# Handling of the `consts` semaphore in the GpSimd gather loops of the edge pass and of the scatter edge pass

A Trainium2 kernel in raw Bass, reviewed for correctness before it was run.

## The reference

~~~python
import numpy as np
import jax
import jax.numpy as jnp
def _softmax(x, axis=-1):
    return jax.nn.softmax(x, axis=axis)
def _gelu(x):
    return jax.nn.gelu(x, approximate=True)
def _silu(x):
    return jax.nn.silu(x)
def _sigmoid(x):
    return jax.nn.sigmoid(x)
def _layernorm(x, axis=-1, eps=1e-05):
    m = jnp.mean(x, axis=axis, keepdims=True)
    v = jnp.var(x, axis=axis, keepdims=True)
    return (x - m) / jnp.sqrt(v + eps)
def _scatter_add(tgt, idx, src, axis=0):
    return tgt.at[idx].add(src)
def _segment_sum(src, seg, n):
    return jax.ops.segment_sum(src, seg, n)
kernel_name = 'mk_gnn_preln_d4_gnn_r8_3448a7'
def setup_inputs(seed: int=0):
    np.random.seed(seed)
    _w = jnp.asarray
    def _rec_inputs():
        import jax
        import jax.numpy as jnp
        _gk = jax.random.key(seed)
        x = 0.4998 + 0.2887 * jax.random.normal(jax.random.fold_in(_gk, 1), (12500, 16), jnp.float32)
        _s = jax.random.randint(jax.random.fold_in(_gk, 2), (200000,), 0, 12500, jnp.int32)
        _d = jax.random.randint(jax.random.fold_in(_gk, 3), (200000,), 0, 12500, jnp.int32)
        _loop = jnp.arange(12500, dtype=jnp.int32)
        src = jnp.concatenate([_s, _d, _loop])
        dst = jnp.concatenate([_d, _s, _loop])
        _o = jnp.argsort(dst, stable=True)
        src = src[_o]
        dst = dst[_o]
        edge_attr_16 = -0.00010739 + 0.99994 * jax.random.normal(jax.random.fold_in(_gk, 12), (412500, 16), jnp.float32)
        edge_attr_6 = jax.random.uniform(jax.random.fold_in(_gk, 13), (412500, 6), jnp.float32, 0.0, 1)
        edge_attr_8 = -5.3897e-05 + 0.999841 * jax.random.normal(jax.random.fold_in(_gk, 14), (412500, 8), jnp.float32)
        edge_type_90 = jax.random.randint(jax.random.fold_in(_gk, 16), (412500,), 0, 90, jnp.int32)
        edge_weight = jax.random.uniform(jax.random.fold_in(_gk, 17), (412500,), jnp.float32, 0.0, 1)
        node_vec1 = -0.00472126 + 0.997171 * jax.random.normal(jax.random.fold_in(_gk, 18), (12500, 1), jnp.float32)
        return (x, src, dst, edge_attr_16, edge_attr_6, edge_attr_8, edge_type_90, edge_weight, node_vec1)
    x, src, dst, edge_attr_16, edge_attr_6, edge_attr_8, edge_type_90, edge_weight, node_vec1 = _rec_inputs()
    def _L0_gnn_setup():
        import jax, jax.numpy as jnp
        import numpy as np
        N_NODES = 12500
        key = jax.random.key(seed)
        k1, k2, k3, k4 = jax.random.split(key, 4)
        E = 400000
        D = 16
        x = jax.random.uniform(k1, (N_NODES, D), dtype=jnp.float32)
        edge_index = jax.random.randint(k2, (2, E), 0, N_NODES, dtype=jnp.int64)
        edge_probs = jax.random.uniform(k3, (E,), dtype=jnp.float32)
        weight = jnp.ones((D,), dtype=jnp.float32)
        self_loop_weight = jnp.asarray(0.1, dtype=jnp.float32)
        return {'x': x, 'edge_index': edge_index, 'edge_probs': edge_probs, 'weight': weight, 'self_loop_weight': self_loop_weight}
    _L0_gnn_all = _L0_gnn_setup()
    _L0_gnn_in = {k: v for k, v in _L0_gnn_all.items() if k in ('weight', 'self_loop_weight')}
    del _L0_gnn_all
    def _L1_gnn_setup():
        import jax, jax.numpy as jnp
        import numpy as np
        N_NODES = 12500
        N_EDGES = 400000
        D_NODE = 16
        D_EDGE = 8
        D_HIDDEN = 16
        key = jax.random.key(seed)
        ks = jax.random.split(key, 8)
        node_features = jax.random.normal(ks[0], (N_NODES, D_NODE), dtype=jnp.float32)
        edge_attr_e3nn = jax.random.normal(ks[1], (N_EDGES, D_EDGE), dtype=jnp.float32)
        node_attr_scalar_raw = jax.random.normal(ks[2], (N_NODES, 1), dtype=jnp.float32)
        W_msg_tp = jax.random.normal(ks[3], (D_NODE, D_EDGE, D_HIDDEN), dtype=jnp.float32)
        W_msg_lin = jax.random.normal(ks[4], (D_HIDDEN, D_HIDDEN), dtype=jnp.float32)
        W_upd_tp = jax.random.normal(ks[5], (D_NODE, D_HIDDEN, D_HIDDEN), dtype=jnp.float32)
        W_upd_lin = jax.random.normal(ks[6], (D_HIDDEN, D_NODE), dtype=jnp.float32)
        edge_index = jax.random.randint(ks[7], (2, N_EDGES), 0, N_NODES, dtype=jnp.int64)
        return {'node_features': node_features, 'edge_attr_e3nn': edge_attr_e3nn, 'node_attr_scalar_raw': node_attr_scalar_raw, 'W_msg_tp': W_msg_tp, 'W_msg_lin': W_msg_lin, 'W_upd_tp': W_upd_tp, 'W_upd_lin': W_upd_lin, 'edge_index': edge_index}
    _L1_gnn_all = _L1_gnn_setup()
    _L1_gnn_in = {k: v for k, v in _L1_gnn_all.items() if k in ('W_msg_tp', 'W_msg_lin', 'W_upd_tp', 'W_upd_lin')}
    del _L1_gnn_all
    def _L2_gnn_setup():
        import jax, jax.numpy as jnp
        import numpy as np
        N, E, IN, OUT, R, B = (6250, 100000, 16, 16, 90, 30)
        key = jax.random.key(seed)
        ks = jax.random.split(key, 9)
        h = jax.random.normal(ks[0], (N, IN), dtype=jnp.float32)
        he = jax.random.normal(ks[1], (E, IN), dtype=jnp.float32)
        Ws = jax.random.normal(ks[2], (OUT, IN), dtype=jnp.float32) * 0.1
        Wa = jax.random.normal(ks[3], (1, 3 * OUT), dtype=jnp.float32) * 0.1
        weight = jax.random.normal(ks[4], (B, IN, OUT), dtype=jnp.float32) * 0.1
        w_comp = jax.random.normal(ks[5], (R, B), dtype=jnp.float32) * 0.1
        src = jax.random.randint(ks[6], (E,), 0, N)
        dst = jax.random.randint(ks[7], (E,), 0, N)
        rel_type = jax.random.randint(ks[8], (E,), 0, R)
        return {'h': h, 'he': he, 'Ws': Ws, 'Wa': Wa, 'weight': weight, 'w_comp': w_comp, 'src': src, 'dst': dst, 'rel_type': rel_type}
    _L2_gnn_all = _L2_gnn_setup()
    _L2_gnn_in = {k: v for k, v in _L2_gnn_all.items() if k in ('Ws', 'Wa', 'weight', 'w_comp')}
    del _L2_gnn_all
    def _L3_gnn_setup():
        import jax, jax.numpy as jnp
        import numpy as np
        LATENT = 16
        KDIM = 128
        EDIM = 6
        DEPTH = 4
        N_NODES = 6250
        N_EDGES = 100000
        def _kernel_net(edge_attr, kW1, kb1, kW2, kb2, kW3, kb3):
            h = jax.nn.gelu(edge_attr @ kW1 + kb1)
            h = jax.nn.gelu(h @ kW2 + kb2)
            return h @ kW3 + kb3
        key = jax.random.key(seed)
        ks = jax.random.split(key, 12)
        inp = {'nodes': jax.random.normal(ks[0], (N_NODES, LATENT), dtype=jnp.float32), 'edge_index': jax.random.randint(ks[1], (2, N_EDGES), 0, N_NODES, dtype=jnp.int64), 'edge_attr': jax.random.uniform(ks[2], (N_EDGES, EDIM), dtype=jnp.float32), 'kW1': jax.random.normal(ks[3], (EDIM, KDIM), dtype=jnp.float32) / np.sqrt(EDIM), 'kb1': jnp.zeros((KDIM,), dtype=jnp.float32), 'kW2': jax.random.normal(ks[4], (KDIM, KDIM), dtype=jnp.float32) / np.sqrt(KDIM), 'kb2': jnp.zeros((KDIM,), dtype=jnp.float32), 'kW3': jax.random.normal(ks[5], (KDIM, LATENT * LATENT), dtype=jnp.float32) / np.sqrt(KDIM), 'kb3': jnp.zeros((LATENT * LATENT,), dtype=jnp.float32), 'root_W': jax.random.normal(ks[6], (DEPTH, LATENT, LATENT), dtype=jnp.float32) / np.sqrt(LATENT), 'root_b': jnp.zeros((DEPTH, LATENT), dtype=jnp.float32)}
        return inp
    _L3_gnn_all = _L3_gnn_setup()
    _L3_gnn_in = {k: v for k, v in _L3_gnn_all.items() if k in ('kW1', 'kb1', 'kW2', 'kb2', 'kW3', 'kb3', 'root_W', 'root_b')}
    del _L3_gnn_all
    return {'x': x, 'src': src, 'dst': dst, 'edge_attr_16': edge_attr_16, 'edge_attr_6': edge_attr_6, 'edge_attr_8': edge_attr_8, 'edge_type_90': edge_type_90, 'edge_weight': edge_weight, 'node_vec1': node_vec1, 'L0_gnn_weight': _L0_gnn_in['weight'], 'L0_gnn_self_loop_weight': _L0_gnn_in['self_loop_weight'], 'L1_gnn_W_msg_tp': _L1_gnn_in['W_msg_tp'], 'L1_gnn_W_msg_lin': _L1_gnn_in['W_msg_lin'], 'L1_gnn_W_upd_tp': _L1_gnn_in['W_upd_tp'], 'L1_gnn_W_upd_lin': _L1_gnn_in['W_upd_lin'], 'L2_gnn_Ws': _L2_gnn_in['Ws'], 'L2_gnn_Wa': _L2_gnn_in['Wa'], 'L2_gnn_weight': _L2_gnn_in['weight'], 'L2_gnn_w_comp': _L2_gnn_in['w_comp'], 'L3_gnn_kW1': _L3_gnn_in['kW1'], 'L3_gnn_kb1': _L3_gnn_in['kb1'], 'L3_gnn_kW2': _L3_gnn_in['kW2'], 'L3_gnn_kb2': _L3_gnn_in['kb2'], 'L3_gnn_kW3': _L3_gnn_in['kW3'], 'L3_gnn_kb3': _L3_gnn_in['kb3'], 'L3_gnn_root_W': _L3_gnn_in['root_W'], 'L3_gnn_root_b': _L3_gnn_in['root_b']}
def reference(x, src, dst, edge_attr_16, edge_attr_6, edge_attr_8, edge_type_90, edge_weight, node_vec1, L0_gnn_weight, L0_gnn_self_loop_weight, L1_gnn_W_msg_tp, L1_gnn_W_msg_lin, L1_gnn_W_upd_tp, L1_gnn_W_upd_lin, L2_gnn_Ws, L2_gnn_Wa, L2_gnn_weight, L2_gnn_w_comp, L3_gnn_kW1, L3_gnn_kb1, L3_gnn_kW2, L3_gnn_kb2, L3_gnn_kW3, L3_gnn_kb3, L3_gnn_root_W, L3_gnn_root_b):
    import jax
    import jax.numpy as jnp
    def _L0_gnn_ref(x, edge_index, edge_probs, weight, self_loop_weight):
        import jax, jax.numpy as jnp
        import numpy as np
        N_NODES = 12500
        src = edge_index[0]
        dst = edge_index[1]
        messages = x[src] * edge_probs[:, None] * weight
        out = jax.ops.segment_sum(messages, dst, num_segments=N_NODES)
        out = out + x * self_loop_weight
        return jnp.clip(x + out, 0.0, 1.0)
    def _L1_gnn_ref(node_features, edge_attr_e3nn, node_attr_scalar_raw, W_msg_tp, W_msg_lin, W_upd_tp, W_upd_lin, edge_index):
        import jax, jax.numpy as jnp
        import numpy as np
        N_NODES = 12500
        N_EDGES = 400000
        D_NODE = 16
        D_EDGE = 8
        D_HIDDEN = 16
        n_nodes = node_features.shape[0]
        row = edge_index[0]
        col = edge_index[1]
        norm_msg_tp = 1.0 / np.float32(np.sqrt(D_NODE * D_EDGE))
        norm_upd_tp = 1.0 / np.float32(np.sqrt(D_NODE * D_HIDDEN))
        norm_lin = 1.0 / np.float32(np.sqrt(D_HIDDEN))
        x_j = node_features[col]
        m = jnp.einsum('ei,ej,ijh->eh', x_j, edge_attr_e3nn, W_msg_tp) * norm_msg_tp
        m = jax.nn.silu(m)
        m = m @ W_msg_lin * norm_lin
        agg = jax.ops.segment_sum(m, row, num_segments=n_nodes)
        u = jnp.einsum('ni,nh,ihk->nk', node_features, agg, W_upd_tp) * norm_upd_tp
        u = jax.nn.silu(u)
        u = u @ W_upd_lin * norm_lin
        return node_features + u
    def _L2_gnn_ref(h, he, Ws, Wa, weight, w_comp, src, dst, rel_type):
        import jax, jax.numpy as jnp
        import numpy as np
        N, E, IN, OUT, R, B = (6250, 100000, 16, 16, 90, 30)
        n_nodes, in_dim = h.shape
        num_bases, _, out_dim = weight.shape
        num_rels = w_comp.shape[0]
        V = weight.reshape(in_dim, num_bases, out_dim)
        W_rel = jnp.matmul(w_comp, V).reshape(num_rels, in_dim, out_dim)
        h_src = h[src]
        z_src = h_src @ Ws.T
        z_dst = h[dst] @ Ws.T
        z_e = he @ Ws.T
        e = jnp.concatenate([z_src, z_e, z_dst], axis=1) @ Wa.T
        msg = jnp.einsum('ei,eio->eo', h_src, W_rel[rel_type]) * e
        h_out = jax.ops.segment_sum(msg, dst, num_segments=n_nodes)
        return h_out
    def _L3_gnn_ref(nodes, edge_attr, kW1, kb1, kW2, kb2, kW3, kb3, root_W, root_b, edge_index):
        import jax, jax.numpy as jnp
        import numpy as np
        LATENT = 16
        KDIM = 128
        EDIM = 6
        DEPTH = 4
        N_NODES = 6250
        N_EDGES = 100000
        def _kernel_net(edge_attr, kW1, kb1, kW2, kb2, kW3, kb3):
            h = jax.nn.gelu(edge_attr @ kW1 + kb1)
            h = jax.nn.gelu(h @ kW2 + kb2)
            return h @ kW3 + kb3
        src, dst = (edge_index[0], edge_index[1])
        n = nodes.shape[0]
        w = _kernel_net(edge_attr, kW1, kb1, kW2, kb2, kW3, kb3).reshape(-1, LATENT, LATENT)
        deg = jax.ops.segment_sum(jnp.ones((src.shape[0],), nodes.dtype), dst, num_segments=n)
        inv_deg = jnp.where(deg > 0, 1.0 / jnp.maximum(deg, 1.0), 0.0)[:, None]
        for i in range(DEPTH):
            msg = jnp.einsum('ei,eio->eo', nodes[src], w)
            agg = jax.ops.segment_sum(msg, dst, num_segments=n)
            agg = agg * inv_deg
            nodes = jax.nn.gelu(agg + nodes @ root_W[i] + root_b[i])
        return nodes
    edge_index = jnp.stack([src, dst])
    h = jnp.maximum(_layernorm(x, axis=-1), 0.0)
    x = x + _L0_gnn_ref(h, edge_index, edge_weight, L0_gnn_weight, L0_gnn_self_loop_weight)
    h = jnp.maximum(_layernorm(x, axis=-1), 0.0)
    x = x + _L1_gnn_ref(h, edge_attr_8, node_vec1, L1_gnn_W_msg_tp, L1_gnn_W_msg_lin, L1_gnn_W_upd_tp, L1_gnn_W_upd_lin, edge_index)
    h = jnp.maximum(_layernorm(x, axis=-1), 0.0)
    x = x + _L2_gnn_ref(h, edge_attr_16, L2_gnn_Ws, L2_gnn_Wa, L2_gnn_weight, L2_gnn_w_comp, src, dst, edge_type_90)
    h = jnp.maximum(_layernorm(x, axis=-1), 0.0)
    x = x + _L3_gnn_ref(h, edge_attr_6, L3_gnn_kW1, L3_gnn_kb1, L3_gnn_kW2, L3_gnn_kb2, L3_gnn_kW3, L3_gnn_kb3, L3_gnn_root_W, L3_gnn_root_b, edge_index)
    return x
_drawn_inputs = setup_inputs
def setup_inputs(seed=0):
    import zlib
    import numpy as np
    out = dict(_drawn_inputs(seed))
    spreads = {'L0_gnn_weight': (1.0, 0.2),
     'L3_gnn_kb1': (0.0, 0.1),
     'L3_gnn_kb2': (0.0, 0.1),
     'L3_gnn_kb3': (0.0, 0.1),
     'L3_gnn_root_b': (0.0, 0.1)}
    factors = {}
    for name, (base, spread) in spreads.items():
        noise = np.random.default_rng([zlib.crc32(name.encode()), seed]).standard_normal(out[name].shape)
        drawn = base * np.exp(spread * noise) if base else spread * noise
        out[name] = jnp.asarray(drawn.astype(out[name].dtype))
    for name, factor in factors.items():
        out[name] = (out[name] * factor).astype(out[name].dtype)
    return out
~~~

## The kernel before

This version passed the check below.

Parts that the change does not touch are left out, as marked.

~~~python
from contextlib import ExitStack, contextmanager
import numpy as np
import concourse.bass as bass
from concourse import mybir
F32 = mybir.dt.float32
I32 = mybir.dt.int32
BF16 = mybir.dt.bfloat16
F16 = mybir.dt.float16
ALU = mybir.AluOpType
ACT = mybir.ActivationFunctionType
AX = mybir.AxisListType.X
P = 128
N = 12500
E = 412500
D = 16
NQ = -(-N // P)
NP_ = P * NQ
C = 16
G = 4
GROUPS = C // G
HALVES = 2
T = -(-E // (P * C * HALVES)) * C * HALVES
EP = P * T
TURNS = T // (C * HALVES)
DD = D * D
CE = C * P
GE = G * P
RELS = 90
BASES = 30
KDIM = 128
EDIM = 6
EDGE8 = 8
DEPTH = 4
LN_EPS = 1e-5
OWNERS = P // D
RANGE = NP_ // OWNERS
BANK = 4
RCOLS = RANGE // BANK
BLOCKS = -(-NQ // 8)
# ... lines 40 to 49 left out
def phase(nc, *names):
    sems = [nc.alloc_semaphore(unique(nc, n)) for n in names]
# ... lines 52 to 61 left out
def build(nc, a, out):
    with ExitStack() as ctx:
        def sb(name, shape, dt=F32, where=ctx):
            return where.enter_context(nc.sbuf_tensor(unique(nc, name), shape, dt))
        def ps(name, shape, where, dt=F32):
            return where.enter_context(nc.psum_tensor(unique(nc, name), shape, dt))
        def dram(name, shape, dt=F32):
            return nc.dram_tensor(name, shape, dt).ap()
# ... lines 70 to 114 left out
        SB = dict(locals())
# ... lines 116 to 142 left out
def constants(nc, a, SB):
# ... lines 144 to 167 left out
    with ExitStack() as ctx:
        ii = ctx.enter_context(nc.sbuf_tensor(unique(nc, "iota_i32"), [P, RANGE], I32))
        with phase(nc, "zeroed", "loaded", "iota_made", "dve_step") as (block, zeroed, loaded, iota_made, dve_step):
            @block.gpsimd
            def _(pool):
                pool.iota(ii[:, :], pattern=[[1, RANGE]], base=0, channel_multiplier=0).then_inc(iota_made, 1)
                pool.wait_ge(dve_step, 3)
                pool.iota(ii[:, 0:1], pattern=[[0, 1]], base=0, channel_multiplier=1).then_inc(iota_made, 1)
            @block.sync
            def _(sp):
# ... lines 178 to 214 left out
def destinations(nc, a, SB):
    cont, contz, joins = SB["cont"], SB["contz"], SB["joins"]
    with ExitStack() as ctx:
        ti = ctx.enter_context(nc.sbuf_tensor(unique(nc, "ends_i32"), [P, T], I32))
        si = ctx.enter_context(nc.sbuf_tensor(unique(nc, "starts_i32"), [P, T], I32))
        tf = ctx.enter_context(nc.sbuf_tensor(unique(nc, "ends_f32"), [P, T], F32))
        small = ctx.enter_context(nc.sbuf_tensor(unique(nc, "ends_small"), [P, 4], F32))
        diag = ctx.enter_context(nc.sbuf_tensor(unique(nc, "first_diag"), [P, P], F32))
        ones = ctx.enter_context(nc.sbuf_tensor(unique(nc, "first_ones"), [P, P], F32))
        first_row = ctx.enter_context(nc.psum_tensor(unique(nc, "first_row"), [P, P], F32))
# ... lines 225 to 260 left out
def relation_weights(nc, a, SB):
    with ExitStack() as ctx:
        basis = ctx.enter_context(nc.sbuf_tensor(unique(nc, "basis"), [BASES, D, D], F32))
        comp = ctx.enter_context(nc.sbuf_tensor(unique(nc, "comp"), [BASES, RELS], F32))
        made = ctx.enter_context(nc.sbuf_tensor(unique(nc, "rel_made"), [RELS, D, D], F32))
        back = ctx.enter_context(nc.sbuf_tensor(unique(nc, "rel_back"), [RELS, D, D], F32))
        ws = ctx.enter_context(nc.sbuf_tensor(unique(nc, "ws"), [D, D], F32))
        wa = ctx.enter_context(nc.sbuf_tensor(unique(nc, "wa"), [D, 3], F32))
        war = ctx.enter_context(nc.sbuf_tensor(unique(nc, "wa_rep"), [D, 3, P], F32))
        p_rel = ctx.enter_context(nc.psum_tensor(unique(nc, "p_rel"), [RELS, DD], F32))
        p_vec = ctx.enter_context(nc.psum_tensor(unique(nc, "p_vec"), [P, 3 * D], F32))
# ... lines 272 to 321 left out
def store_table(nc, rows, table):
    with phase(nc, "stored") as (block, stored):
        @block.sync
        def _(sp):
            sp.dma_start(table.rearrange("(p q) f -> p (q f)", p=P), rows[:, :]).then_inc(stored, 16)
            sp.wait_ge(stored, 16)
def gather_chunk(pool, dst, width, table, idx, done):
    for j in range(C):
        pool.indirect_dma_start(
            out=dst[:, j * width:(j + 1) * width], out_offset=None, in_=table,
            in_offset=bass.IndirectOffsetOnAxis(ap=idx[:, j:j + 1], axis=0)).then_inc(done, 16)
def edge_pass(nc, a, SB, kind, table):
    W = 16 if kind == "weighted" else 32
    F = 32 if kind == "relational" else 16
    sums = SB["sums32"] if F == 32 else SB["sums16"]
    sums_v = sums[0:EP, :].rearrange("(p t) f -> p (t f)", p=P)
    cont, contz = SB["cont"], SB["contz"]
    tail = SB["agg"]
    with ExitStack() as ctx:
        def sb(name, shape, dt=F32):
            return ctx.enter_context(nc.sbuf_tensor(unique(nc, name), shape, dt))
        def ps(name, shape):
            return ctx.enter_context(nc.psum_tensor(unique(nc, name), shape, F32))
        idx = sb("idx", [P, HALVES, C], I32)
        got = sb("got", [P, HALVES, C * W])
        msg = sb("msg", [P, HALVES, F, C])
        mask = sb("mask", [P, HALVES, F, C])
        run = sb("run", [P, HALVES, F, C])
        outb = sb("outb", [P, HALVES, C, F])
        if kind == "weighted":
            attr = sb("attr", [P, HALVES, C])
            dstb = sb("dstb", [P, HALVES, C])
            hist = ps("hist", [P, NQ])
        if kind != "weighted":
            prod = sb("prod", [P, 2, G * DD])
            wmat = [ps(f"wmat{k}", [P, G * DD]) for k in range(2)]
        if kind == "relational":
            types = sb("types", [RELS, HALVES, CE], I32)
            onehot = sb("onehot", [RELS, HALVES, CE])
            attr = sb("attr", [P, HALVES, C * D])
            eprod = sb("eprod", [P, C * D])
            esum = sb("esum", [P, C])
            emix = sb("emix", [P, C])
        if kind == "kernel_net":
            attr = sb("attr", [EDIM, HALVES, CE])
            h1p = [ps(f"h1p{k}", [P, GE]) for k in range(2)]
            h2p = [ps(f"h2p{k}", [P, GE]) for k in range(2)]
            h1 = sb("h1", [KDIM, 2, GE])
            h2 = sb("h2", [KDIM, 2, GE])
        if kind == "weighted":
            keys_i = sb("keys_i", [P, HALVES, C], I32)
            hp = sb("hp", [P, C], F32)
            hq = sb("hq", [P, C], F32)
            hk = sb("hk", [P, C], F32)
            ht = sb("ht", [P, C], F32)
            hti = sb("hti", [P, C], I32)
            ohp = sb("ohp", [P, HALVES, C, P], BF16)
            ohq = sb("ohq", [P, HALVES, C, NQ], BF16)
        names = ["idx_in0", "idx_in1", "attr_in0", "attr_in1", "got_in0", "got_in1", "got_used0", "got_used1",
                 "attr_used0", "attr_used1", "w_made", "w_used", "h1_made", "h1_ready", "h2_made", "h2_ready",
                 "hot_made", "hot_used", "out_made", "stored0", "stored1", "dve_step", "consts"]
        with phase(nc, *names) as (block, *sems):
            S = dict(zip(names, sems))
            idx_in, attr_in, got_in, got_used, attr_used, stored = (
                [S[f"{n}0"], S[f"{n}1"]] for n in ("idx_in", "attr_in", "got_in", "got_used", "attr_used", "stored"))
            w_made, w_used, dve_step, out_made = S["w_made"], S["w_used"], S["dve_step"], S["out_made"]
            consts = S["consts"]
            attr_dmas = {"weighted": 2, "relational": 2, "kernel_net": 1}[kind]
            @block.sync
            def _(sp):
                def load(i, b, first=False):
                    k = i * HALVES + b
                    if not first:
                        sp.wait_ge(got_in[b], i * (16 * C))
                        sp.wait_ge(attr_used[b], i)
                    sp.dma_start(idx[:, b, :], a["src"][:, bass.ts(k, C)]).then_inc(idx_in[b], 16)
                    if kind == "weighted":
                        sp.dma_start(attr[:, b, :], a["edge_weight"][:, bass.ts(k, C)]).then_inc(attr_in[b], 16)
                        sp.dma_start(keys_i[:, b, :], a["dst"][:, bass.ts(k, C)]).then_inc(attr_in[b], 16)
                    if kind == "relational":
                        sp.dma_start(attr[:, b, :], a["edge_attr_16"][:, bass.ts(k, C * D)]).then_inc(attr_in[b], 16)
                        sp.dma_start(types[:, b, :], a["edge_type_90"][bass.ts(k, CE)].partition_broadcast(RELS)).then_inc(attr_in[b], 16)
                    if kind == "kernel_net":
                        sp.dma_start(attr[:, b, :], a["edge_attr_6"][:, bass.ts(k, CE)]).then_inc(attr_in[b], 16)
                def store(i, b):
                    k = i * HALVES + b
                    sp.wait_ge(out_made, k + 1)
                    sp.dma_start(sums_v[:, bass.ts(k, C * F)], outb[:, b, :, :].rearrange("p j f -> p (j f)")).then_inc(stored[b], 16)
                for b in range(HALVES):
                    load(0, b, first=True)
                with sp.Fori(1, TURNS) as i:
                    for b in range(HALVES):
                        load(i, b)
                        store(i - 1, b)
                for b in range(HALVES):
                    store(TURNS - 1, b)
                for b in range(HALVES):
                    sp.wait_ge(stored[b], 16 * TURNS)
            @block.gpsimd
            def _(pool):
                with pool.Fori(0, TURNS) as i:
                    for b in range(HALVES):
                        pool.wait_ge(got_used[b], i)
                        pool.wait_ge(idx_in[b], (i + 1) * 16)
                        pool.wait_ge(consts, 1)
                        gather_chunk(pool, got[:, b, :], W, table, idx[:, b, :], got_in[b])
            @block.tensor
            def _(pe):
                if kind == "weighted":
                    pe.matmul(hist[:, :], SB["zero_b"][:, 0:P], SB["zero_b"][:, 0:NQ], start=True, stop=False, skip_group_check=True)
                    with pe.Fori(0, TURNS) as i:
                        for b in range(HALVES):
                            pe.wait_ge(S["hot_made"], i * HALVES + b + 1)
                            for j in range(C):
                                mm = pe.matmul(hist[:, :], ohp[:, b, j, :], ohq[:, b, j, :], start=False, stop=False, skip_group_check=True)
                            mm.then_inc(S["hot_used"], 1)
                    return
                def matrices(s, s2, weights, moving):
                    pe.wait_ge(w_used, s + 1)
                    for j in range(G):
                        mm = pe.matmul(wmat[s2][:, j * DD:(j + 1) * DD], weights[:, j * P:(j + 1) * P], moving, start=True, stop=True)
                    mm.then_inc(w_made, 1)
                if kind == "relational":
                    with pe.Fori(0, TURNS) as i:
                        for b in range(HALVES):
                            pe.wait_ge(S["hot_made"], i * HALVES + b + 1)
                            for g in range(GROUPS):
                                matrices(i * HALVES * GROUPS + b * GROUPS + g, g % 2, onehot[:, b, g * GE:(g + 1) * GE], SB["wrel"][:, :])
                    return
                def layer1(i, n):
                    b, g = divmod(n, GROUPS)
                    if g == 0:
                        pe.wait_ge(attr_in[b], (i + 1) * 16)
                    pe.wait_ge(S["h1_ready"], i * 8 + n + 1)
                    mm = pe.matmul(h1p[n % 2][:, :], SB["k1"][:, :], attr[:, b, g * GE:(g + 1) * GE], start=True, stop=True)
                    mm.then_inc(S["h1_made"], 1)
                def layer2(i, n):
                    pe.wait_ge(S["h1_ready"], i * 8 + n + 3)
                    pe.wait_ge(S["h2_ready"], i * 8 + n + 1)
                    pe.matmul(h2p[n % 2][:, :], SB["k2"][:, :], h1[:, n % 2, :], start=True, stop=True).then_inc(S["h2_made"], 1)
                def layer3(i, n):
                    pe.wait_ge(S["h2_ready"], i * 8 + n + 3)
                    matrices(i * 8 + n, n % 2, h2[:, n % 2, :], SB["k3"][:, :])
                last = HALVES * GROUPS
                with pe.Fori(0, TURNS) as i:
                    layer1(i, 0)
                    layer1(i, 1)
                    layer2(i, 0)
                    for n in range(last):
                        if n + 2 < last:
                            layer1(i, n + 2)
                        if n + 1 < last:
                            layer2(i, n + 1)
                        layer3(i, n)
            @block.scalar
            def _(act):
                if kind != "kernel_net":
                    return
                def gelu1(i, n):
                    act.wait_ge(S["h1_made"], i * 8 + n + 1)
                    act.wait_ge(S["h2_made"], i * 8 + n + 1)
                    act.activation(h1[:, n % 2, :], h1p[n % 2][:, :], ACT.Gelu_apprx_tanh, bias=SB["b1"][:, 0:1]).then_inc(S["h1_ready"], 1)
                def gelu2(i, n):
                    act.wait_ge(S["h2_made"], i * 8 + n + 3)
                    act.wait_ge(w_made, i * 8 + n + 1)
                    act.activation(h2[:, n % 2, :], h2p[n % 2][:, :], ACT.Gelu_apprx_tanh, bias=SB["b2"][:, 0:1]).then_inc(S["h2_ready"], 1)
                last = HALVES * GROUPS
                with act.Fori(0, TURNS) as i:
                    gelu1(i, 0)
                    gelu1(i, 1)
                    gelu2(i, 0)
                    for n in range(last):
                        if n + 2 < last:
                            gelu1(i, n + 2)
                        if n + 1 < last:
                            gelu2(i, n + 1)
            @block.vector
            def _(dve):
                early = 2 if kind == "kernel_net" else 0
                dve.memset(run[:, 1, :, :], 0.0).then_inc(consts, 1)
                dve.wait_ge(consts, 1)
                if kind != "weighted":
                    dve.sem_inc(w_used, 2)
                if kind == "kernel_net":
                    for n in ("h1_ready", "h2_ready", "h2_made", "w_made"):
                        dve.sem_inc(S[n], 2)
                def hot_relations(i, b):
                    dve.wait_ge(attr_in[b], (i + 1) * 32)
                    dve.wait_ge(w_made, i * 8 + 4 * b - 4 + early) if b else dve.wait_ge(w_made, i * 8)
                    dve.tensor_scalar(onehot[:, b, :], types[:, b, :], SB["iota_col"][0:RELS, 0:1], None, ALU.is_equal).then_inc(S["hot_made"], 1)
                def hot_places(i, b, c):
                    c.step(dve.tensor_copy(hk[:, :], keys_i[:, b, :]))
                    split_index(dve, c, hk[:, :], NQ, hp[:, :], hq[:, :], hti[:, :], ht[:, :])
                    dve.wait_ge(S["hot_used"], i * HALVES)
                    for j in range(C):
                        dve.tensor_scalar(ohp[:, b, j, :], SB["iota_b"][:, :], hp[:, j:j + 1], None, ALU.is_equal)
                        ins = dve.tensor_scalar(ohq[:, b, j, :], SB["iota_b"][:, 0:NQ], hq[:, j:j + 1], None, ALU.is_equal)
                    ins.then_inc(S["hot_made"], 1)
                def chunk(i, b, c):
                    k = i * HALVES + b
                    rows_v = got[:, b, :].rearrange("p (j f) -> p j f", f=W)
                    c.step(dve.tensor_copy(mask[:, b, :, :], bcast(contz[:, bass.ts(k, C)], 1, F)))
                    if kind == "weighted":
                        dve.wait_ge(attr_in[b], (i + 1) * 32)
                        hot_places(i, b, c)
                        dve.wait_ge(got_in[b], (i + 1) * (16 * C))
                        c.step(dve.tensor_tensor(msg[:, b, :, :], rows_v.rearrange("p j f -> p f j"), bcast(attr[:, b, :], 1, F), ALU.mult))
                        dve.sem_inc(got_used[b], 1)
                        dve.sem_inc(attr_used[b], 1)
                    else:
                        dve.wait_ge(got_in[b], (i + 1) * (16 * C))
# ... lines 533 to 558 left out
                    if kind != "weighted":
                        dve.sem_inc(got_used[b], 1)
                        dve.sem_inc(attr_used[b], 1)
                    c.step(dve.scalar_tensor_tensor(
                        out=msg[:, b, :, 0:1].rearrange("p f j -> p (f j)"), in0=run[:, 1 - b, :, C - 1:C].rearrange("p f j -> p (f j)"),
# ... lines 564 to 582 left out
def node_slots(nc, SB):
    deg, node_at, stat = SB["inv_deg"], SB["node_at"], SB["stat"]
    incl, has, t2 = stat[:, 0, :], stat[:, 1, :], stat[:, 2, :]
    with ExitStack() as ctx:
        ones = ctx.enter_context(nc.sbuf_tensor(unique(nc, "slot_ones"), [P, NQ], F32))
        off = ctx.enter_context(nc.psum_tensor(unique(nc, "slot_off"), [P, 1], F32))
# ... lines 589 to 594 left out
            def _(dve):
                c = Chain(dve, dve_step)
                c.step(dve.memset(ones[:, :], 1.0))
                dve.tensor_tensor_scan(incl, ones[:, :], deg[:, :], 0.0, ALU.mult, ALU.add).then_inc(scanned, 1)
                c.step(dve.tensor_scalar(has, deg[:, :], 0.0, None, ALU.is_gt))
                dve.wait_ge(offset, 1)
                c.step(dve.tensor_scalar(t2, incl, off[:, 0:1], -1.0 - EP, ALU.add, ALU.add))
                c.step(dve.tensor_tensor(t2, t2, has, ALU.mult))
                c.step(dve.tensor_scalar(node_at[:, :], t2, float(EP), None, ALU.add))
                c.step(dve.tensor_scalar(deg[:, :], deg[:, :], 1.0, None, ALU.max))
                c.step(dve.reciprocal(deg[:, :], deg[:, :]))
                c.step(dve.tensor_tensor(deg[:, :], deg[:, :], has, ALU.mult))
def collect(nc, SB, sums, F):
    agg = SB["agg"]
    with ExitStack() as ctx:
        fixed = ctx.enter_context(nc.sbuf_tensor(unique(nc, "fixed"), [P, F], F32))
        carry = ctx.enter_context(nc.psum_tensor(unique(nc, "carry"), [P, F], F32))
        with phase(nc, "carried", "fix_in", "fix_made", "fix_out", "all_in") as (block, carried, fix_in, fix_made, fix_out, all_in):
            @block.tensor
            def _(pe):
                pe.matmul(carry[:, :], SB["joins"][:, :], agg[:, 0:F], start=True, stop=True).then_inc(carried, 1)
            @block.vector
            def _(dve):
                dve.wait_ge(fix_in, 16)
                dve.wait_ge(carried, 1)
                dve.tensor_tensor(fixed[:, :], fixed[:, :], carry[:, :], ALU.add).then_inc(fix_made, 1)
            @block.gpsimd
            def _(pool):
                at = bass.IndirectOffsetOnAxis(ap=SB["fix_at"][:, 0:1], axis=0)
                pool.indirect_dma_start(out=fixed[:, :], out_offset=None, in_=sums, in_offset=at).then_inc(fix_in, 16)
                pool.wait_ge(fix_made, 1)
                pool.indirect_dma_start(out=sums, out_offset=at, in_=fixed[:, :], in_offset=None).then_inc(fix_out, 16)
                pool.wait_ge(fix_out, 16)
                for q in range(NQ):
                    pool.indirect_dma_start(
                        out=agg[:, q * F:(q + 1) * F], out_offset=None, in_=sums,
                        in_offset=bass.IndirectOffsetOnAxis(ap=SB["node_at"][:, q:q + 1], axis=0)).then_inc(all_in, 16)
                pool.wait_ge(all_in, 16 * NQ)
def node_update_0(nc, SB):
    x, h, h3, tmp, tmp3 = SB["x"], SB["h"], SB["h3"], SB["tmp"], SB["tmp3"]
    agg3 = SB["agg"][:, 0:NQ * D].rearrange("p (q f) -> p q f", f=D)
    with phase(nc, "dve_step") as (block, dve_step):
        @block.vector
        def _(dve):
            c = Chain(dve, dve_step)
            c.step(dve.tensor_tensor(tmp3, agg3, bcast(SB["w_scale"][:, :], 1, NQ), ALU.mult))
            c.step(dve.scalar_tensor_tensor(out=tmp[:, :], in0=h[:, :], scalar=SB["slw"][:, 0:1], in1=tmp[:, :], op0=ALU.mult, op1=ALU.add))
            c.step(dve.tensor_tensor(tmp[:, :], tmp[:, :], h[:, :], ALU.add))
            c.step(dve.tensor_scalar(tmp[:, :], tmp[:, :], 0.0, 1.0, ALU.max, ALU.min))
            c.step(dve.tensor_tensor(x[:, :], x[:, :], tmp[:, :], ALU.add))
def edge_pass_scatter(nc, a, SB, table):
    SPLITS = 3
    HOTS = 4
    with ExitStack() as ctx:
        def sb(name, shape, dt=F32):
            return ctx.enter_context(nc.sbuf_tensor(unique(nc, name), shape, dt))
        idx = sb("idx", [P, HALVES, C], I32)
        attr = sb("attr", [EDGE8, HALVES, CE])
        got = sb("got", [P, HALVES, C * D])
        prod = sb("prod", [P, 2, G * DD])
        msg = sb("msg", [P, HALVES, C * D])
        act_msg = sb("act_msg", [P, HALVES, C * D])
        rest = sb("rest", [P, C * D])
        parts = sb("parts", [P, SPLITS, C * D], BF16)
        owner = sb("owner", [P, OWNERS, C], BF16)
        spread = sb("spread", [P, HALVES, C, SPLITS, P], BF16)
        hot = sb("hot", [P, HOTS, RANGE], BF16)
        result = sb("result", [P, RANGE])
        turned = sb("turned", [P, 13, P])
        names = ["idx_in0", "idx_in1", "attr_in0", "attr_in1", "got_in0", "got_in1", "got_used0", "got_used1",
                 "w_made", "w_used", "msg_made", "silu_made", "spread_made", "spread_used", "hot_made", "hot_used",
                 "dve_step", "consts"]
        with ExitStack() as pctx:
            wmat = [pctx.enter_context(nc.psum_tensor(unique(nc, f"wmat{k}"), [P, G * DD], F32)) for k in range(2)]
            acc = [pctx.enter_context(nc.psum_tensor(unique(nc, f"acc{k}"), [P, 512], F32)) for k in range(BANK)]
            with phase(nc, *names) as (block, *sems):
                S = dict(zip(names, sems))
                idx_in, attr_in, got_in, got_used = (
                    [S[f"{n}0"], S[f"{n}1"]] for n in ("idx_in", "attr_in", "got_in", "got_used"))
                w_made, w_used, consts = S["w_made"], S["w_used"], S["consts"]
                @block.sync
                def _(sp):
                    def load(i, b, first=False):
                        k = i * HALVES + b
                        if not first:
                            sp.wait_ge(got_in[b], i * (16 * C))
                            sp.wait_ge(w_made, i * 8 + (4 * b - 4))
                        sp.dma_start(idx[:, b, :], a["dst"][:, bass.ts(k, C)]).then_inc(idx_in[b], 16)
                        sp.dma_start(attr[:, b, :], a["edge_attr_8"][:, bass.ts(k, CE)]).then_inc(attr_in[b], 16)
                    for b in range(HALVES):
                        load(0, b, first=True)
                    with sp.Fori(1, TURNS) as i:
                        for b in range(HALVES):
                            load(i, b)
                @block.gpsimd
                def _(pool):
                    with pool.Fori(0, TURNS) as i:
                        for b in range(HALVES):
                            pool.wait_ge(got_used[b], i)
                            pool.wait_ge(idx_in[b], (i + 1) * 16)
                            pool.wait_ge(consts, 1)
                            gather_chunk(pool, got[:, b, :], D, table, idx[:, b, :], got_in[b])
                @block.tensor
                def _(pe):
                    for k in range(BANK):
                        pe.matmul(acc[k][:, 0:RCOLS], SB["zero_b"][:, 0:P], SB["zero_b"][:, 0:RCOLS], start=True, stop=False, skip_group_check=True)
                    with pe.Fori(0, TURNS) as i:
                        for b in range(HALVES):
                            pe.wait_ge(attr_in[b], (i + 1) * 16)
                            for g in range(GROUPS):
                                pe.wait_ge(w_used, i * 8 + b * 4 + g + 1)
                                for j in range(G):
                                    t = g * G + j
                                    mm = pe.matmul(wmat[g % 2][:, j * DD:(j + 1) * DD], attr[:, b, t * P:(t + 1) * P], SB["wtp"][:, :], start=True, stop=True)
                                mm.then_inc(w_made, 1)
                        for b in range(HALVES):
                            pe.wait_ge(S["spread_made"], i * HALVES + b + 1)
                            for j in range(C):
                                pe.wait_ge(S["hot_made"], i * (HALVES * C) + b * C + j + 1)
                                for s in range(SPLITS):
                                    for k in range(BANK):
                                        mm = pe.matmul(acc[k][:, 0:RCOLS], spread[:, b, j, s, :], hot[:, j % HOTS, k * RCOLS:(k + 1) * RCOLS],
                                                       start=False, stop=False, skip_group_check=True)
                                mm.then_inc(S["hot_used"], 1)
                @block.scalar
                def _(act):
                    with act.Fori(0, TURNS) as i:
                        for b in range(HALVES):
                            act.wait_ge(S["msg_made"], i * HALVES + b + 1)
                            act.activation(act_msg[:, b, :], msg[:, b, :], ACT.Silu, scale=float(1.0 / np.float32(np.sqrt(D * EDGE8)))).then_inc(S["silu_made"], 1)
                @block.vector
                def _(dve):
                    dve.memset(rest[:, 0:1], 0.0).then_inc(consts, 1)
                    dve.wait_ge(consts, 1)
                    dve.sem_inc(w_used, 2)
                    dve.sem_inc(S["hot_used"], HOTS)
                    def messages(i, b, c):
                        rows_v = got[:, b, :].rearrange("p (j f) -> p j f", f=D)
                        dve.wait_ge(got_in[b], (i + 1) * (16 * C))
                        s0 = i * 8 + b * 4
                        def product(g):
                            dve.wait_ge(w_made, s0 + g + 1)
                            dve.tensor_tensor(
                                prod[:, g % 2, :].rearrange("p (j o i) -> p j o i", j=G, o=D),
                                wmat[g % 2][:, :].rearrange("p (j o i) -> p j o i", j=G, o=D),
                                bcast(rows_v[:, g * G:(g + 1) * G, :], 2, D), ALU.mult).then_inc(w_used, 1)
                        def reduce(g):
                            dve.wait_ge(w_used, s0 + g + 1 + 2)
                            c.step(dve.tensor_reduce(
                                msg[:, b, g * G * D:(g + 1) * G * D].rearrange("p (j o) -> p j o", j=G),
                                prod[:, g % 2, :].rearrange("p (j o i) -> p j o i", j=G, o=D), AX, ALU.add))
                        product(0)
                        for g in range(1, GROUPS):
                            product(g)
                            reduce(g - 1)
                        reduce(GROUPS - 1)
                        dve.sem_inc(S["msg_made"], 1)
                        dve.sem_inc(got_used[b], 1)
                    def spread_out(i, b, c):
                        k = i * HALVES + b
                        for o in range(OWNERS):
                            ins = dve.tensor_scalar(owner[:, o, :], SB["srange"][:, bass.ts(k, C)], float(o), None, ALU.is_equal)
                        c.step(ins)
                        dve.wait_ge(S["silu_made"], k + 1)
                        m = act_msg[:, b, :]
                        c.step(dve.tensor_copy(parts[:, 0, :], m))
                        c.step(dve.tensor_tensor(rest[:, :], m, parts[:, 0, :], ALU.subtract))
                        c.step(dve.tensor_copy(parts[:, 1, :], rest[:, :]))
                        c.step(dve.tensor_tensor(rest[:, :], rest[:, :], parts[:, 1, :], ALU.subtract))
                        c.step(dve.tensor_copy(parts[:, 2, :], rest[:, :]))
                        dve.wait_ge(S["hot_used"], i * (HALVES * C) + HOTS)
                        for s in range(SPLITS):
                            ins = dve.tensor_tensor(
                                spread[:, b, :, s, :].rearrange("p j (o f) -> p j o f", o=OWNERS),
                                bcast(parts[:, s, :].rearrange("p (j f) -> p j f", f=D), 2, OWNERS),
                                bcast(owner[:, :, :].rearrange("p o j -> p j o"), 3, D), ALU.mult)
                        ins.then_inc(S["spread_made"], 1)
                    with dve.Fori(0, TURNS) as i:
                        c = Chain(dve, S["dve_step"], base=i * 20)
                        for b in range(HALVES):
                            messages(i, b, c)
                        for b in range(HALVES):
                            spread_out(i, b, c)
                            for j in range(C):
                                dve.wait_ge(S["hot_used"], i * (HALVES * C) + b * C + j + 1)
                                dve.tensor_scalar(hot[:, j % HOTS, :], SB["iota_place"][:, :], SB["splace"][:, bass.ds(i * (HALVES * C) + b * C + j, 1)],
                                                  None, ALU.is_equal).then_inc(S["hot_made"], 1)
                        assert c.n == 20, c.n
                    dve.wait_ge(S["hot_used"], TURNS * HALVES * C + HOTS)
                    for k in range(BANK):
                        dve.tensor_copy(result[:, k * RCOLS:(k + 1) * RCOLS], acc[k][:, 0:RCOLS])
        out_v = SB["scattered"].rearrange("(o r) f -> r o f", o=OWNERS)
        with ExitStack() as pctx:
            tp = [pctx.enter_context(nc.psum_tensor(unique(nc, f"tp{k}"), [P, P], F32)) for k in range(2)]
            with phase(nc, "turned_p", "turned_s", "stored", "loaded") as (block, turned_p, turned_s, stored, loaded):
                @block.tensor
                def _(pe):
                    for n in range(13):
                        w = min(P, RANGE - n * P)
                        if n >= 2:
                            pe.wait_ge(turned_s, n - 1)
# ... lines 796 to 811 left out
def node_update_1(nc, SB):
# ... lines 813 to 816 left out
    with ExitStack() as ctx:
        aggT = ctx.enter_context(nc.sbuf_tensor(unique(nc, "aggT"), [P, 2, P], F32))
        linT = ctx.enter_context(nc.sbuf_tensor(unique(nc, "linT"), [P, 2, P], F32))
        prod = ctx.enter_context(nc.sbuf_tensor(unique(nc, "uprod"), [P, 8, DD], F32))
        u = ctx.enter_context(nc.sbuf_tensor(unique(nc, "u"), [P, 2, P], F32))
        us = ctx.enter_context(nc.sbuf_tensor(unique(nc, "us"), [P, 2, P], F32))
        usT = ctx.enter_context(nc.sbuf_tensor(unique(nc, "usT"), [P, 2, P], F32))
        p1 = ctx.enter_context(nc.psum_tensor(unique(nc, "up1"), [P, 512], F32))
        p2 = ctx.enter_context(nc.psum_tensor(unique(nc, "up2"), [P, 512], F32))
        pm = [ctx.enter_context(nc.psum_tensor(unique(nc, f"upm{k}"), [P, 4 * DD], F32)) for k in range(2)]
# ... lines 827 to 901 left out
def kernel_rows(nc, SB, depth):
    h, tmp, rows3 = SB["h"], SB["tmp"], SB["rows3"]
    with ExitStack() as ctx:
        hT = ctx.enter_context(nc.sbuf_tensor(unique(nc, "hT"), [P, 2, P], F32))
        pt = [ctx.enter_context(nc.psum_tensor(unique(nc, f"pt{k}"), [P, P], F32)) for k in range(2)]
        pz = [ctx.enter_context(nc.psum_tensor(unique(nc, f"pz{k}"), [P, 2 * P], F32)) for k in range(2)]
# ... lines 908 to 995 left out
def kernel(**inputs):
# ... lines 997 to 1000 left out
    for name, v in layout(inputs).items():
        arrays[f"in_{name}"] = v
        aps[name] = nc.dram_tensor(f"in_{name}", v.shape, mybir.dt.from_np(v.dtype), kind="ExternalInput").ap()
    out = nc.dram_tensor("out_nodes", (N, D), F32, kind="ExternalOutput").ap()
# ... lines 1005 to 1008 left out
~~~

## The change

In both edge passes the gather loop on GpSimd no longer stops at `consts` before each chunk, because the gathers neither read nor write anything the vector engine's opening memset touches. Instead, the loop increments `consts` once per chunk just before issuing the sixteen indirect DMAs. The vector engine keeps its own start-up wait on `consts` after the memset. Index loads, buffer hand-back through `got_used` and the gathers themselves stay as they were.

~~~diff
--- before.py
+++ after.py
@@ -422,9 +422,9 @@
                 with pool.Fori(0, TURNS) as i:
                     for b in range(HALVES):
                         pool.wait_ge(got_used[b], i)
                         pool.wait_ge(idx_in[b], (i + 1) * 16)
-                        pool.wait_ge(consts, 1)
+                        pool.sem_inc(consts, 1)
                         gather_chunk(pool, got[:, b, :], W, table, idx[:, b, :], got_in[b])
             @block.tensor
             def _(pe):
                 if kind == "weighted":
@@ -691,9 +691,9 @@
                     with pool.Fori(0, TURNS) as i:
                         for b in range(HALVES):
                             pool.wait_ge(got_used[b], i)
                             pool.wait_ge(idx_in[b], (i + 1) * 16)
-                            pool.wait_ge(consts, 1)
+                            pool.sem_inc(consts, 1)
                             gather_chunk(pool, got[:, b, :], D, table, idx[:, b, :], got_in[b])
                 @block.tensor
                 def _(pe):
                     for k in range(BANK):
~~~

## The check

The check is the build for the chip, then a run in the instruction-level simulator with its race detector on. The run must end, and the outputs must be finite and agree with the reference within bounds. The ways it can end:

A. it passes
B. a data race: two accesses to the same memory (SBUF, PSUM or DRAM) that nothing orders, a PSUM bank conflict among them
C. a semaphore race: a wait that different increments can meet, or an increment or clear that is not ordered with a wait and can change what the wait sees
D. deadlock or hang: instructions wait on each other for ever, whether the build finds the cycle, the simulator stops, or the run times out
E. NaN or inf turns up in an output or on the way
F. wrong values: finite, but they differ from the reference by more than the check allows
G. a read of memory that was never written or still holds another tile's data, or an access out of bounds
H. the build refuses the kernel: no space, an operand or instruction that the hardware rules do not allow, or a check of the builder such as low-precision accumulation
I. the chip stops the program with an error

## The review, before the run

**`consts`, the only semaphore whose use changes.** Before, it had one producer, `dve.memset(run[:, 1, :, :], 0.0).then_inc(consts, 1)`, and two waiters: `dve.wait_ge(consts, 1)` and GpSimd. Now GpSimd is a second producer.

- The vector engine's wait still asks for 1. The memset supplies 1, and each GpSimd chunk supplies 1.
- T = ceil(412500 / 4096) · 32 = 3232, so TURNS = 101 and GpSimd adds 202. The total is 203 against a threshold of 1.
- The question is whether GpSimd's first increments are ordered after the vector wait.

**Tracing GpSimd at i = 0.**
- `pool.wait_ge(got_used[b], i)` asks for 0 and passes at once.
- `pool.wait_ge(idx_in[b], (i + 1) * 16)` asks for 16, which comes from SP's `load(0, b, first=True)`. With `first=True` SP waits on nothing.
- Then `pool.sem_inc(consts, 1)` executes. Nothing on this path comes from the vector engine.
- So the increments for b = 0 and b = 1 of trip 0 are concurrent with both the memset's increment and the wait.
- From i = 1 on, `got_used[b]` ≥ 1 comes from the vector engine after its wait, so the remaining 200 increments are ordered.

`dve.wait_ge(consts, 1)` can therefore be met by the memset or by GpSimd, and a pass no longer proves that the memset finished. In time, the memset covers 256 or 512 fp32 elements per partition and should win. The index load has a fixed DMA cost of about 2 µs (the Trainium skill, "DMA: Bandwidth & Descriptors"). That the memset is what meets the wait would then be luck of timing, not an order.

**What the wait protects.**
- In `edge_pass` the first chunk reads `run[:, 1 - b, :, C - 1:C]` with b = 0, which is the zeroed half. A same-engine read after write still needs a semaphore (the Trainium skill, "VectorE: DVE Perf Modes"). Later `c.step` waits lie between the two, so a data race on `run` is less likely to be what is reported first.
- In `edge_pass_scatter` the memset covers only `rest[:, 0:1]`, which `spread_out` rewrites before reading. The semaphore has the same fault there, at `dve.memset(rest[:, 0:1], 0.0).then_inc(consts, 1)`.

**Other semaphores with mixed producers, for comparison.** `h2_made` receives `dve.sem_inc(S[n], 2)` and PE's increments. PE's first `layer2` needs `h1_ready` ≥ 3, which needs `gelu1`, which needs `h2_made` ≥ 1 from the vector engine. PE's increment is thus ordered after the seed. No such chain exists for `consts`.

**The wait GpSimd lost.** The gathers write `got` and read `idx` and `table`; the memset touches `run` or `rest`. GpSimd needed nothing from `consts`. `got` is still guarded by `got_used[b]`, and `idx` by `idx_in[b]` and SP's `sp.wait_ge(got_in[b], i * (16 * C))`.

**Checked and found safe.**
- Deadlock: a wait was removed and increments were added; no wait lost a producer.
- Shapes, dtypes, PSUM banks and PE accumulation are untouched.
- `sem_inc` is already used inside a `Fori` on the vector engine (`dve.sem_inc(got_used[b], 1)`), so the form should build. A count of 203 is small.
- Numerics are unchanged.
- Uninitialised reads: the memset is still issued first on the in-order vector queue.

**Least trusted place:** `pool.sem_inc(consts, 1)` at i = 0 against `dve.wait_ge(consts, 1)`. It is reached first in the weighted edge pass. The remaining doubt is whether the detector judges the possible orders or only the one that ran.

A 0.10, B 0.05, C 0.80, D 0.01, E 0.005, F 0.01, G 0.005, H 0.015, I 0.005

Forecast: C

## The result

The version failed with a semaphore race.

~~~text
SemaphoreRace: Pool (I-606) increments semaphore 122:consts_526 from 1 to 2 and is not ordered after DVE (I-765)'s wait for it >= 1, which can be met by DVE (I-762) (incremented it to 1) and also by this update: on hardware the wait may pass after either.
~~~

## The repair

A later version passed the same check. Against the failing version:

~~~diff
--- before.py
+++ after.py
@@ -373,19 +373,19 @@
             hp = sb("hp", [P, C], F32)
             hq = sb("hq", [P, C], F32)
             hk = sb("hk", [P, C], F32)
             ht = sb("ht", [P, C], F32)
             hti = sb("hti", [P, C], I32)
             ohp = sb("ohp", [P, HALVES, C, P], BF16)
             ohq = sb("ohq", [P, HALVES, C, NQ], BF16)
         names = ["idx_in0", "idx_in1", "attr_in0", "attr_in1", "got_in0", "got_in1", "got_used0", "got_used1",
                  "attr_used0", "attr_used1", "w_made", "w_used", "h1_made", "h1_ready", "h2_made", "h2_ready",
-                 "hot_made", "hot_used", "out_made", "stored0", "stored1", "dve_step", "consts"]
+                 "hot_made", "hot_used", "out_made", "stored0", "stored1", "dve_step", "consts", "turn_open"]
         with phase(nc, *names) as (block, *sems):
             S = dict(zip(names, sems))
             idx_in, attr_in, got_in, got_used, attr_used, stored = (
                 [S[f"{n}0"], S[f"{n}1"]] for n in ("idx_in", "attr_in", "got_in", "got_used", "attr_used", "stored"))
             w_made, w_used, dve_step, out_made = S["w_made"], S["w_used"], S["dve_step"], S["out_made"]
             consts = S["consts"]
             attr_dmas = {"weighted": 2, "relational": 2, "kernel_net": 1}[kind]
             @block.sync
             def _(sp):
@@ -417,19 +417,19 @@
                     store(TURNS - 1, b)
                 for b in range(HALVES):
                     sp.wait_ge(stored[b], 16 * TURNS)
             @block.gpsimd
             def _(pool):
                 with pool.Fori(0, TURNS) as i:
                     for b in range(HALVES):
                         pool.wait_ge(got_used[b], i)
                         pool.wait_ge(idx_in[b], (i + 1) * 16)
-                        pool.sem_inc(consts, 1)
+                        pool.sem_inc(S["turn_open"], 1)
                         gather_chunk(pool, got[:, b, :], W, table, idx[:, b, :], got_in[b])
             @block.tensor
             def _(pe):
                 if kind == "weighted":
                     pe.matmul(hist[:, :], SB["zero_b"][:, 0:P], SB["zero_b"][:, 0:NQ], start=True, stop=False, skip_group_check=True)
                     with pe.Fori(0, TURNS) as i:
                         for b in range(HALVES):
                             pe.wait_ge(S["hot_made"], i * HALVES + b + 1)
                             for j in range(C):
@@ -657,19 +657,19 @@
         rest = sb("rest", [P, C * D])
         parts = sb("parts", [P, SPLITS, C * D], BF16)
         owner = sb("owner", [P, OWNERS, C], BF16)
         spread = sb("spread", [P, HALVES, C, SPLITS, P], BF16)
         hot = sb("hot", [P, HOTS, RANGE], BF16)
         result = sb("result", [P, RANGE])
         turned = sb("turned", [P, 13, P])
         names = ["idx_in0", "idx_in1", "attr_in0", "attr_in1", "got_in0", "got_in1", "got_used0", "got_used1",
                  "w_made", "w_used", "msg_made", "silu_made", "spread_made", "spread_used", "hot_made", "hot_used",
-                 "dve_step", "consts"]
+                 "dve_step", "consts", "turn_open"]
         with ExitStack() as pctx:
             wmat = [pctx.enter_context(nc.psum_tensor(unique(nc, f"wmat{k}"), [P, G * DD], F32)) for k in range(2)]
             acc = [pctx.enter_context(nc.psum_tensor(unique(nc, f"acc{k}"), [P, 512], F32)) for k in range(BANK)]
             with phase(nc, *names) as (block, *sems):
                 S = dict(zip(names, sems))
                 idx_in, attr_in, got_in, got_used = (
                     [S[f"{n}0"], S[f"{n}1"]] for n in ("idx_in", "attr_in", "got_in", "got_used"))
                 w_made, w_used, consts = S["w_made"], S["w_used"], S["consts"]
                 @block.sync
@@ -686,19 +686,19 @@
                     with sp.Fori(1, TURNS) as i:
                         for b in range(HALVES):
                             load(i, b)
                 @block.gpsimd
                 def _(pool):
                     with pool.Fori(0, TURNS) as i:
                         for b in range(HALVES):
                             pool.wait_ge(got_used[b], i)
                             pool.wait_ge(idx_in[b], (i + 1) * 16)
-                            pool.sem_inc(consts, 1)
+                            pool.sem_inc(S["turn_open"], 1)
                             gather_chunk(pool, got[:, b, :], D, table, idx[:, b, :], got_in[b])
                 @block.tensor
                 def _(pe):
                     for k in range(BANK):
                         pe.matmul(acc[k][:, 0:RCOLS], SB["zero_b"][:, 0:P], SB["zero_b"][:, 0:RCOLS], start=True, stop=False, skip_group_check=True)
                     with pe.Fori(0, TURNS) as i:
                         for b in range(HALVES):
                             pe.wait_ge(attr_in[b], (i + 1) * 16)
                             for g in range(GROUPS):
~~~

## Which parts matter

Each of these was run through the same check:

- only the part of the repair at lines 382 to 382 (from `"hot_made", "hot_used", "out_made", "stored0", "stored1", "dve_step", `) of the failing version: failed with a semaphore race, as before
- only the part of the repair at lines 666 to 666 (from `"dve_step", "consts"]`) of the failing version: failed with a semaphore race, as before
- the repair without its part at lines 426 to 426 (from `pool.sem_inc(consts, 1)`) of the failing version: failed with a semaphore race, as before
- the repair without its part at lines 695 to 695 (from `pool.sem_inc(consts, 1)`) of the failing version: failed with a semaphore race, as before

## Why

**The fault.** `consts` is the start-up semaphore of the vector engine. The memset raises it, `dve.memset(run[:, 1, :, :], 0.0).then_inc(consts, 1)` in `edge_pass` and `dve.memset(rest[:, 0:1], 0.0).then_inc(consts, 1)` in `edge_pass_scatter`. `dve.wait_ge(consts, 1)` then waits for it. In the failing version GpSimd also raises it, with `pool.sem_inc(consts, 1)` before every gather chunk.

**Nothing orders GpSimd's early increments after that wait.**
- In trip i = 0, `pool.wait_ge(got_used[b], i)` asks for 0 and passes at once.
- `pool.wait_ge(idx_in[b], (i + 1) * 16)` asks for 16, which SP's `load(0, b, first=True)` supplies without waiting for anybody.
- Neither wait needs the vector engine, so the increments for b = 0 and b = 1 of trip 0 are concurrent with the memset and with the wait.
- From i = 1, `got_used[b]` must have reached 1, which the vector engine raises only after its wait. Those increments are ordered.

**The message.** The semaphore starts at 0 and the memset adds 1, so a step "from 1 to 2" can only be GpSimd's first increment, for i = 0 and b = 0. In the simulated run the memset therefore came first, and the wait got the value it was meant to get. The detector objects because the order could be the other way: the wait for at least 1 "can be met by DVE (I-762) (incremented it to 1) and also by this update". A pass of the wait then no longer proves that the memset finished.

**The repair.** Both `pool.sem_inc(consts, 1)` lines become `pool.sem_inc(S["turn_open"], 1)`. The memset is then the only producer of `consts`, and the wait again has one meaning. This cures the fault and does not merely silence the check. No printed line waits on `turn_open`, so its increments order nothing.

**Which parts matter.** The runs decide this.
- Adding the name to either list alone failed as before.
- The repair without its part at line 426 failed, and so did the repair without its part at line 695. The two passes hold the same fault independently, and both replacements are needed.
- The list entries remove no race. They are needed only because `S["turn_open"]` looks the name up in that list. A version without them was not run.

**The removed GpSimd wait** is not the fault. The repaired version does not restore it and passes. The gathers read `idx` and `table` and write `got`, none of which the memset touches.

**A smaller repair.** Deleting both GpSimd increments should do as well, since nothing needs `turn_open`; not run. Restoring `pool.wait_ge(consts, 1)` gives the version before the change, which passed.

**Not settled.** The message does not say which pass `consts_526` belongs to, and the code that calls the passes is left out.

## On a chip

The checker's point holds on hardware, since the wait could pass on GpSimd's increment before the memset completes, but wrong values look unlikely. By the code, `rest` is rewritten before it is read, and the printed read of the zeroed half of `run` comes after other vector instructions; the Trainium skill, "VectorE: DVE Perf Modes", reports that one intervening vector instruction removed the stale read it measured. No run on a chip is shown.

## The review in hindsight

The review forecast the right letter for the right cause. The deciding step was tracing GpSimd at i = 0: `got_used[b]` is asked for 0, `idx_in[b]` comes from an SP load that waits on nothing, and so "Nothing on this path comes from the vector engine". It also separated the two unordered increments of each pass from the 200 that `got_used` orders.

Its timing guess, that the memset should win, agrees with the message's step from 1 to 2. It did not let that guess argue for a pass. The doubt it left open, whether the detector judges possible orders or only the one that ran, is answered by the message: it names both increments that can meet the wait.

One statement is not confirmed by the message. "It is reached first in the weighted edge pass" fits the reference, where the layer that uses `edge_weight` comes first and feeds the later ones, but the message names no pass and the code that calls the passes is left out. The part runs show the fault in both passes, as the review said.

## What to carry to other kernels

When a change adds an increment to an existing semaphore, list every wait on it and ask whether the new increment is ordered after each wait that it could help to meet in place of the increments that wait is meant for. Trace the first loop trip separately: a hand-back wait that asks for 0 orders nothing, though the same line does from the next trip on. A run in which the intended producer came first is no defence, since the check rejects the possible other order. If the same edit stands in several places, repair each one, because either place left alone still failed here.
